# A change to a kernel

A Trainium2 kernel in raw Bass. Each change is traced through the code before it is run; then its result is given, and at the end why.

## The inputs

The reference program's inputs, by name, type and shape:

~~~text
x: float32 [8, 128, 256]
ctx_2048: float32 [8, 128, 256]
mask_Bx1x2048_fk1: float32 [8, 1, 256]
mask_BxS2_bk0: bool [8, 128]
L0_xattn_Wq: float32 [128, 128]
L0_xattn_bq: float32 [128]
L0_xattn_Wk: float32 [128, 128]
L0_xattn_bk: float32 [128]
L0_xattn_Wv: float32 [128, 128]
L0_xattn_bv: float32 [128]
L0_ffn_gate_w: float32 [256, 8]
L0_ffn_gate_b: float32 [8]
L0_ffn_w1: float32 [8, 256, 1024]
L0_ffn_b1: float32 [8, 1024]
L0_ffn_w2: float32 [8, 1024, 256]
L0_ffn_b2: float32 [8, 256]
L1_xattn_context_lens: int32 [1]
L1_xattn_Wq: float32 [256, 256]
L1_xattn_bq: float32 [256]
L1_xattn_gq: float32 [256]
L1_xattn_Wk: float32 [256, 256]
L1_xattn_bk: float32 [256]
L1_xattn_gk: float32 [256]
L1_xattn_Wv: float32 [256, 256]
L1_xattn_bv: float32 [256]
L1_xattn_Wk_img: float32 [256, 256]
L1_xattn_bk_img: float32 [256]
L1_xattn_gk_img: float32 [256]
L1_xattn_Wv_img: float32 [256, 256]
L1_xattn_bv_img: float32 [256]
L1_xattn_Wo: float32 [256, 256]
L1_xattn_bo: float32 [256]
L1_ffn_W1: float32 [1024, 256]
L1_ffn_b1: float32 [1024]
L1_ffn_W2: float32 [256, 1024]
L1_ffn_b2: float32 [256]
L1_ffn_s_act1: float32 [1]
L1_ffn_s_act2: float32 [1]
L2_xattn_Wq: float32 [256, 2048]
L2_xattn_Wk: float32 [256, 2048]
L2_xattn_Wv: float32 [256, 2048]
L2_xattn_Wo: float32 [2048, 256]
L2_ffn_W: float32 [256, 256]
L2_ffn_b: float32 [256]
L2_ffn_lora_A: float32 [8, 16, 256]
L2_ffn_lora_B: float32 [8, 256, 16]
L2_ffn_gate_w: float32 [8, 256]
L2_ffn_gate_b: float32 [8]
L3_ffn_attn_norm_w: float32 [256]
L3_ffn_q_w: float32 [2048, 256]
L3_ffn_k_w: float32 [512, 256]
L3_ffn_v_w: float32 [512, 256]
L3_ffn_o_w: float32 [256, 2048]
L3_ffn_q_norm_w: float32 [128]
L3_ffn_k_norm_w: float32 [128]
L3_ffn_ffn_norm_w: float32 [256]
L3_ffn_gate_w: float32 [8, 256]
L3_ffn_wg: float32 [8, 176, 256]
L3_ffn_wu: float32 [8, 176, 256]
L3_ffn_wd: float32 [8, 256, 176]
~~~

## The kernel

This version passes the check below. Parts that the changes do not touch are left out, as marked.

~~~python
from contextlib import ExitStack
import numpy as np
import concourse.bass as bass
from concourse import mybir
# ... lines 5 to 10 stand in the diff
B, T, D = 8, 128, 256
NT = B * T
KD = D // 128
NE = 8
H = 16
NEG = 1.0e6
F0 = 1024
FC = F0 // 128
# ... lines 19 to 23 left out
LN_FIRST = B
class Arena:
    def __init__(self, base):
        self.base, self.at = base, 0
    def view(self, shape, dtype=F32):
# ... lines 29 to 34 left out
            flat = flat.bitcast(dtype)
        if len(shape) == 2:
            return flat
        names = "abcdef"[:len(shape) - 1]
        return flat.rearrange(f"p ({' '.join(names)}) -> p {' '.join(names)}",
                              **dict(zip(names, shape[1:])))
# ... lines 41 to 47 stand in the diff
    ex = ExitStack()
    with ex:
        def sb(name, shape, dt=F32):
            return ex.enter_context(nc.sbuf_tensor(name, shape, dt))
        def sem(name):
            return ex.enter_context(nc.semaphore(name))
        P = ex.enter_context(nc.psum_tensor("P", [128, 8, 512], F32))
        X = sb("X", [128, B, D])
        XN = sb("XN", [128, B, D])
        XNT = sb("XNT", [128, KD, NT + T])
        CX = sb("CX", [128, B, D])
        CT = sb("CT", [128, KD, NT + T])
        idf = sb("idf", [128, 128])
        idb = sb("idb", [128, 128], BF16)
        ones = sb("ones", [128, 128])
# ... lines 63 to 67 left out
        big1 = sb("big1", [128, 16384])
        big2 = sb("big2", [128, 10240])
        big3 = sb("big3", [128, 10800])
        small = sb("small", [128, 4400])
        sm = Arena(small)
        ld_x, ld_c, ld_id = sem("ld_x"), sem("ld_c"), sem("ld_id")
        cst_p, cst_v = sem("cst_p"), sem("cst_v")
        ln_st, ln_mv, ln_ve, ln_rs, xn_ready = map(
            sem, ("ln_st", "ln_mv", "ln_ve", "ln_rs", "xn_ready"))
        tb_pe, tb_ev = sem("tb_pe"), sem("tb_ev")
        g_step, g_exp = sem("g_step"), sem("g_exp")
        def wait_alone(eng, signal, value):
            if not isinstance(value, int):
                eng.compute_val(value)
                eng.wait_ge(ld_id, 16)
            eng.wait_ge(signal, value)
        def ln_stats(dve, call, u, b, final=None):
            if final:
                wait_alone(dve, *final)
            dve.bn_stats(lstat[:, u, :], X[:, b, :]).then_inc(ln_st, 1)
            wait_alone(dve, ln_st, call + 1)
            dve.bn_aggr(lmv[:, u, :], lstat[:, u, :]).then_inc(ln_mv, 1)
            dve.wait_ge(ln_mv, call + 1)
            dve.tensor_scalar(lve[:, u, :], lmv[:, u, 1:2], EPS_LN, None, ALU.add).then_inc(ln_ve, 1)
        def ln_apply(dve, call, u, b):
            dve.wait_ge(ln_rs, call + 1)
            dve.tensor_scalar(XN[:, b, :], X[:, b, :], lmv[:, u, 0:1], lrs[:, u, :],
                              ALU.subtract, ALU.mult).then_inc(xn_ready, 1)
        def ln_rsqrt(pool, call, u):
            pool.wait_ge(ln_ve, call + 1)
            pool.tensor_tensor(lrs[:, u, :], lve[:, u, :], mhalf[:, 0:1], ALU.pow).then_inc(ln_rs, 1)
        def transposes_pe(pe, s, src):
            for b in range(B):
                pe.wait_ge(xn_ready, B * s + b + 1)
# ... lines 102 to 150 left out
        a_stk = [[sem(f"a_stk{p}{half}") for half in range(2)] for p in range(2)]
        a_ld0, a_ldv, a_qb, a_ve, a_ab, a_free = map(sem, ("a_ld0", "a_ldv", "a_qb", "a_ve", "a_ab", "a_free"))
        def s0_loads(sp):
# ... lines 154 to 157 left out
            sp.dma_start(X[:, 0:2, :], x_cbt[:, 0:2, :]).then_inc(a_ld0, 16)
            for dst, src in ((wqT, a_wqT), (wkT, a_wkT), (bqk[:, 0:1], a_bq), (bqk[:, 1:2], a_bk),
                             (CX[:, 0:2, :], ctx_cbt[:, 0:2, :]), (TMf[:, 0:2 * D], rows(mask_row[:, 0:2 * D]))):
                sp.dma_start(dst, src).then_inc(a_ld, 16)
            sp.dma_start(idf[:, :], ident).then_inc(ld_id, 16)
            sp.wait_ge(a_one, 1)
            sp.dma_start(SCR1, onerow).then_inc(a_exd, 16)
            sp.wait_ge(a_exs, 12)
            sp.dma_start(SCRE[:, 0], exq).then_inc(a_exd, 16)
            sp.dma_start(SCRE[:, 1], exk).then_inc(a_exd, 16)
            sp.dma_start(X[:, 2:8, :], x_cbt[:, 2:8, :]).then_inc(ld_x, 16)
            sp.dma_start(CX[:, 2:8, :], ctx_cbt[:, 2:8, :]).then_inc(ld_c, 16)
            for dst, src in ((wvT, a_wvT), (bvb, rows(a_bv)), (tmT, maskT), (selm, a_sel),
                             (TMf[:, 2 * D:], rows(mask_row[:, 2 * D:]))):
                sp.dma_start(dst, src).then_inc(a_ldv, 16)
            sp.dma_start(CT[:, :, 0:NT], ctxT.rearrange("(k p) n -> p k n", p=128)).then_inc(ld_c, 16)
            sp.wait_ge(a_exd, 48)
        def s0_stack(sp, n, half):
# ... lines 176 to 180 left out
            for i in range(3):
                q = SCR[n, i, 0].rearrange("(d h) t -> d (h t)", h=H)[:, cols]
                k = SCR[n, :, 1].rearrange("j (d h) t -> d j (h t)", h=H)[:, :, cols]
                sp.dma_start(QS[p][24 * i:24 * i + 24, h0:h0 + 8, :].rearrange("p h t -> p (h t)"),
                             q.rearrange("d (a n) -> d a n", a=1).broadcast_to([8, 3, 8 * D])).then_inc(done, 16)
                sp.dma_start(KS[p][24 * i:24 * i + 24, h0:h0 + 8, :].rearrange("p h t -> p (h t)"), k).then_inc(done, 16)
            for e, S in enumerate((QS, KS)):
                sp.dma_start(S[p][72:90, h0:h0 + 8, :], SCRE[n, e].rearrange("r (a t) -> r a t", a=1)
                             .broadcast_to([18, 8, D])).then_inc(done, 16)
        def s0_sp(sp):
            def split_out(n):
                sp.wait_ge(a_parts, n + 1)
                sp.dma_start(SCR[n].rearrange("i a c t -> c (i a) t"),
                             parts.rearrange("p i a t -> p (i a) t")).then_inc(a_scr, 16)
                sp.wait_ge(a_scr, 16 * (n + 1))
            def max_rows(n):
                sp.wait_ge(a_mtc, n + 1)
                for i in range(3):
                    sp.dma_start(QS[n % 2][90 + i:91 + i, :, :].rearrange("p h t -> p (h t)"),
                                 mTs[32 * i:32 * i + 32, :]).then_inc(a_mrow, 16)
# ... lines 201 to 203 left out
            for p in range(2):
                sp.dma_start(KS[p][90:93, :, :].rearrange("p h t -> p (h t)"), SCR1).then_inc(a_exd, 16)
            sp.wait_ge(a_exd, 80)
# ... lines 207 to 211 left out
            max_rows(0)
            for n in range(1, B):
                if n + 1 < B:
                    s0_stack(sp, n + 1, 0)
                if n + 2 < B:
                    split_out(n + 2)
# ... lines 218 to 225 stand in the diff
                if n == 0:
                    pe.wait_ge(a_ld, 96)
                else:
                    pe.wait_ge(a_qb, n)
                if n == 2:
                    pe.wait_ge(ld_c, 32)
# ... lines 232 to 242 left out
            def scores(n, h):
                if h % 8 == 0:
                    pe.wait_ge(a_stk[n % 2][h // 8], 128 * (n // 2) + 128)
# ... lines 246 to 251 left out
            def turned(n, h):
                if h == 0:
                    pe.wait_ge(a_mrow, 48 * n + 48)
                if n == 0 and h == 0:
                    pe.wait_ge(a_exd, 80)
                if n > 0 or h > 1:
                    pe.wait_ge(a_e, H * n + h - 1)
                for c in range(2):
                    t = pe.matmul(P[:, 2 + h % 2, c * D:c * D + D], KS[n % 2][0:93, h, c * 128:c * 128 + 128],
                                  QS[n % 2][0:93, h, :], start=True, stop=True)
                t.then_inc(a_p2, 1)
            def weigh(n, q):
                if q == 0:
                    pe.wait_ge(a_vp, n + 1)
# ... lines 266 to 276 left out
            def place(n):
                pe.wait_ge(a_ab, n + 1)
                if n > 0:
                    pe.wait_ge(a_o, n)
# ... lines 281 to 284 left out
                t.then_inc(a_ot, 1)
# ... lines 286 to 363 left out
        def s0_dve(dve):
            def finish(m, h):
                call = LN_FIRST + m
# ... lines 367 to 443 left out
        def s0_pool(pool):
            def split(n):
                pool.wait_ge(a_qb, n + 1)
                if n == 0:
                    pool.wait_ge(a_ld, 96)
                else:
                    pool.wait_ge(a_scr, 16 * n)
                if n == 2:
                    pool.wait_ge(a_ldv, 80)
                pool.tensor_tensor(qkf, qkb, TM[:, n:n + 1, :].broadcast_to([128, 2, D]), ALU.mult).then_inc(a_qkf, 1)
                pool.wait_ge(a_qkf, n + 1)
                pool.tensor_copy(parts[:, 0], qkf).then_inc(a_p, 1)
                pool.wait_ge(a_p, 3 * n + 1)
                pool.tensor_tensor(qkr, qkf, parts[:, 0], ALU.subtract).then_inc(a_p, 1)
                pool.wait_ge(a_p, 3 * n + 2)
                pool.tensor_copy(parts[:, 1], qkr).then_inc(a_p, 1)
                pool.wait_ge(a_p, 3 * n + 3)
                pool.tensor_tensor(parts[:, 2], qkr, parts[:, 1], ALU.subtract).then_inc(a_parts, 1)
            def scale(m):
                pool.wait_ge(a_rz, m + 1)
                pool.tensor_tensor(Rz, Rz, TM[:, m, :], ALU.mult).then_inc(a_rt, 1)
            def values(n):
# ... lines 466 to 468 left out
                if n == 0:
                    pool.wait_ge(a_zero, 2)
                    pool.wait_ge(a_ldv, 80)
                pool.tensor_tensor(Vt, Vt, bvb.rearrange("p (a d) -> p a d", a=1).broadcast_to([128, 2, 128]),
                                   ALU.add).then_inc(a_cc, 1)
                pool.wait_ge(a_cc, n + 1)
# ... lines 475 to 480 left out
                t.then_inc(a_vp, 1)
# ... lines 482 to 486 left out
            split(1)
            for n in range(B + 2):
                if n >= 2:
                    scale(n - 2)
                    ln_rsqrt(pool, LN_FIRST + n - 2, 0)
                if n < B:
# ... lines 493 to 502 stand in the diff
        LG = sm.view([128, B, NE])
        comb = sm.view([128, B, NE])
        ccomb = sm.view([128, 2, B])
        ge = sm.view([128, B, NE])
        gt = [sm.view([128, B * NE, NE]) for _ in range(2)]
        low = sm.view([128, NE * NE])
# ... lines 509 to 518 stand in the diff
                ins.then_inc(g_step, 1)
                dve.wait_ge(g_step, k[0])
            def over_e(v):
                return v.rearrange("p (b a) -> p b a", a=1).broadcast_to([128, B, NE])
            step(dve.tensor_reduce(gm[:, 0], LG, AX.X, ALU.max))
            step(dve.tensor_tensor(ge, LG, over_e(gm[:, 0]), ALU.subtract))
# ... lines 525 to 528 left out
            for b in range(B):
                o = other[:, b:b + 1, :].broadcast_to([128, NE, NE])
                for g, op in ((0, ALU.is_gt), (1, ALU.is_equal)):
                    t = dve.tensor_tensor(gt[g][:, b * NE:b * NE + NE, :], o, mine[:, b * NE:b * NE + NE, :], op)
            step(t)
            step(dve.tensor_tensor(gt[1].rearrange("p (b e) f -> p b (e f)", b=B),
                                   gt[1].rearrange("p (b e) f -> p b (e f)", b=B),
# ... lines 536 to 544 stand in the diff
            step(dve.tensor_tensor(gm[:, 1], gm[:, 1], gm[:, 2], ALU.add))
            step(dve.reciprocal(gm[:, 3], gm[:, 1]))
            step(dve.tensor_tensor(comb, comb, over_e(gm[:, 3]), ALU.mult))
        def gates_act(act, c):
            act.wait_ge(g_step, 14 * c + 2)
            act.activation(ge, ge, ACT.Exp).then_inc(g_exp, 1)
        def logits_pe(pe, c, weights, loaded, pe_done, act_done, turned):
            pe.wait_ge(loaded[0], loaded[1])
            for t in range(2):
                pe.wait_ge(tb_ev, B * (c - 1) + 4 * t + 4)
                for k in range(KD):
                    m = pe.matmul(P[0:NE, 2 + t, :], weights[:, k, :], XNT[:, k, 512 * t:512 * t + 512],
                                  start=(k == 0), stop=(k == KD - 1))
                m.then_inc(pe_done, 1)
            for b in range(B):
                pe.wait_ge(act_done, b // 4 + 1)
                m = pe.transpose(P[:, 4, b * NE:b * NE + NE], lgT[:, b * T:b * T + T], idf[0:NE, 0:NE])
            m.then_inc(turned, 1)
        def logits_act(act, pe_done, act_done):
            for t in range(2):
                act.wait_ge(pe_done, t + 1)
                act.activation(lgT[:, 512 * t:512 * t + 512], P[0:NE, 2 + t, :], ACT.Copy).then_inc(act_done, 1)
        def s1_sp0(sp):
# ... lines 568 to 687 stand in the diff
        def pairs(eng, steps):
            with eng.Fori(0, B // 2) as i:
                for step in steps:
                    for u in range(2):
                        step(u, 2 * i + u)
        def mine(n, k=1, j=None):
            return k * (n + 2) + (k if j is None else j)
        def before(n, k=1, j=None):
# ... lines 696 to 721 left out
        c_m = [sm.view([128, H]) for _ in range(2)]
        c_rzt = [sm.view([128, H]) for _ in range(2)]
        c_sst, c_vet, c_rst = (sm.view([128, 2, 2]) for _ in range(3))
        (c_ld, c_cur, c_pj, c_qkf, c_v, c_ss, c_ve, c_rs, c_qkn, c_tr, c_qkT, c_kbd, c_s, c_mx, c_sub, c_exp,
         c_t, c_PT, c_pv, c_rz, c_o, c_ot, c_oT, c_y, c_yb, c_x) = (
            sem("c_" + n) for n in ("ld cur pj qkf v ss ve rs qkn tr qkT kbd s mx sub exp t PT pv rz o ot oT y yb x"
# ... lines 728 to 733 stand in the diff
                sp.dma_start(dst, src).then_inc(c_ld, 16)
            for dst, src in ((d_w1f, d_w1.rearrange("(k p) f -> p k f", p=128)),
                             (d_w2f, d_w2.rearrange("(f p) d -> p f d", p=128))):
                sp.dma_start(dst, src).then_inc(d_ld, 16)
        def heads8(u, c):
            return P[:, 4 * u + 2:4 * u + 4, :].rearrange("p a (h t) -> p (a h) t", t=T)
        def s2_pe(pe):
# ... lines 741 to 744 left out
            def project(u, n):
                pe.wait_ge(c_cur, mine(n))
# ... lines 747 to 754 left out
            def turn(u, n):
                pe.wait_ge(c_qkn, mine(n))
                for j in range(4):
                    m = pe.transpose(P[:, 4 * u, j * T:j * T + T],
                                     c_qn[u][:, j // 2, j % 2 * 128:j % 2 * 128 + 128], idf[:, :])
                m.then_inc(c_tr, 1)
            def scores(c):
                def step(u, n):
                    pe.wait_ge(c_kbd, mine(n, 2, c + 1))
                    if c == 0:
                        pe.wait_ge(c_PT, before2(n, u))
                    else:
                        pe.wait_ge(c_sub, mine2(n, u, 1))
                    for a in range(2):
                        m = pe.matmul(P[:, 4 * u + 2 + a, :], c_qT[u][:, c, :],
                                      c_kb[u][:, c, 4 * a:4 * a + 4, :], start=True, stop=True)
                    m.then_inc(c_s, 1)
                return step
            def turn_probs(c):
                def step(u, n):
                    pe.wait_ge(c_exp, mine2(n, u, c + 1))
                    if c == 0:
                        pe.wait_ge(c_sub, mine2(n, u, 2))
                    else:
                        pe.wait_ge(c_PT, mine2(n, u, 1))
                    for h in range(8):
                        m = pe.transpose(heads8(u, c)[:, h, :], c_sc[u][:, 8 * c + h, :], idf[:, :])
                    m.then_inc(c_t, 1)
# ... lines 783 to 803 left out
        def s2_dve(dve):
# ... lines 805 to 810 left out
            def bias(u, n):
# ... lines 812 to 835 left out
                def step(u, n):
                    dve.wait_ge(c_s, mine2(n, u, c + 1))
                    mx = c_m[u][:, 8 * c:8 * c + 8]
                    dve.tensor_reduce(mx, heads8(u, c), AX.X, ALU.max).then_inc(c_mx, 1)
                    dve.wait_ge(c_mx, mine2(n, u, c + 1))
                    dve.wait_ge(c_t, before2(n, u))
                    dve.tensor_tensor(c_sc[u][:, 8 * c:8 * c + 8, :], heads8(u, c),
                                      mx.rearrange("p (h a) -> p h a", a=1).broadcast_to([128, 8, T]),
                                      ALU.subtract).then_inc(c_sub, 1)
# ... lines 845 to 883 left out
                def step(u, n):
                    act.wait_ge(c_sub, mine2(n, u, c + 1))
                    h = c_sc[u][:, 8 * c:8 * c + 8, :]
                    act.activation(h, h, ACT.Exp, scale=0.25).then_inc(c_exp, 1)
                return step
            def copy_probs(c):
                def step(u, n):
                    act.wait_ge(c_t, mine2(n, u, c + 1))
                    act.wait_ge(c_pv, before(n))
                    act.activation(c_pt[u][:, 8 * c:8 * c + 8, :], heads8(u, c), ACT.Copy).then_inc(c_PT, 1)
# ... lines 894 to 899 left out
            def step(u, n):
                wait_alone(pool, sem_used, before(n))
                pool.tensor_copy(xt[u], XNT[:, :, bass.ds(n * T, T)])
                pool.tensor_copy(ct[u], CT[:, :, bass.ds(n * T, T)]).then_inc(sem_cur, 1)
# ... lines 904 to 937 left out
        def s3_dve(dve):
            k = [0]
            def step(ins):
                k[0] += 1
                ins.then_inc(d_st, 1)
                dve.wait_ge(d_st, k[0])
# ... lines 944 to 967 left out
            def bias(b, inv, scale, a, r, m, s):
# ... lines 969 to 1205 left out
        def s5_pe(pe):
# ... lines 1207 to 1217 left out
            def turn(u, n):
                pe.wait_ge(f_c, mine(n))
                pe.wait_ge(f_T, before(n))
                pe.transpose(P[:, u, 0:128], f_xc[u], idf[:, :]).then_inc(f_t, 1)
# ... lines 1222 to 1289 left out
        def s6_pe(pe):
# ... lines 1291 to 1300 left out
            def turn(u, n):
                pe.wait_ge(m_pn, mine(n))
                pe.wait_ge(m_T, before(n))
                pe.transpose(P[:, 2 + u, 0:T], m_t[u], idf[:, :]).then_inc(m_tr, 1)
# ... lines 1305 to 1322 left out
        def s6_dve(dve):
# ... lines 1324 to 1331 left out
            def mask_mul(u, n):
                dve.wait_ge(m_sc, mine(n))
                dve.wait_ge(m_exp, before(n))
                dve.scalar_tensor_tensor(out=m_s[u], in0=P[:, 4 + u, 0:T], scalar=1.0 / 16.0,
                                         in1=m_mul[:, bass.ds(n * T, T)], op0=ALU.mult, op1=ALU.mult).then_inc(m_a, 1)
            def mask_add(u, n):
                dve.wait_ge(m_a, mine(n))
                dve.tensor_tensor(m_s[u], m_s[u], m_add[:, bass.ds(n * T, T)], ALU.add).then_inc(m_b, 1)
            def maximum(u, n):
                dve.wait_ge(m_b, mine(n))
                dve.tensor_reduce(m_mx[u], m_s[u], AX.X, ALU.max, negate=True).then_inc(m_max, 1)
# ... lines 1343 to 1345 left out
            def valid(u, n):
                dve.wait_ge(m_rz, mine(n))
                dve.tensor_tensor(m_r[u], m_r[u], m_val[:, bass.ds(n, 1)], ALU.mult).then_inc(m_rv, 1)
# ... lines 1349 to 1351 left out
            def add(u, n):
                dve.wait_ge(m_y, mine(n))
                dve.tensor_tensor(slot_of(X, n), slot_of(X, n), P[:, 6 + u, 0:D], ALU.add).then_inc(m_x, 1)
# ... lines 1355 to 1358 left out
        def s6_pool(pool):
            pool.sem_inc(m_cur, 2)
            pool.wait_ge(tb_ev, 6 * B)
            def get(u, n):
                wait_alone(pool, m_sc, before(n))
                pool.tensor_copy(m_xt[u], XNT[:, :, bass.ds(n * T, T)]).then_inc(m_cur, 1)
# ... lines 1365 to 1384 left out
        h_pq, h_pkv, h_qt, h_kt, h_s, h_t, h_pv, h_y, i_lg, i_lt, i_up, i_dn = pe_again = (
            a_qk, a_p1, a_p2, a_pv, a_v, a_mt, a_ot, c_pj, c_tr, c_s, c_t, c_pv)
        (h_tab, h_h2, h_r1, h_qrd, h_k1, h_k2, h_krd, h_vs, h_max, h_bias, h_rz, h_pn, h_oT, h_hid, h_x,
         i_LG, i_a, i_acc) = dve_again = (
            a_zero, a_one, a_max, a_m, a_x, a_mp, a_mtc, a_exs, a_free, a_rz, a_o, a_tmq, c_qkf, c_v, c_qkn,
            c_kbd, c_mx, c_sub)
# ... lines 1391 to 1397 stand in the diff
                eng.sem_clear(s)
        def s7_sp(sp):
            for dst, src in ((h_an, rows(h_norm)), (h_fn, rows(i_norm)), (h_qw, rows(h_qn)), (h_kw, rows(h_kn)),
                             (h_c, h_cos), (h_sn, h_sin), (h_ca, causal)):
                sp.dma_start(dst, src).then_inc(h_lt, 16)
            sp.wait_ge(xn_ready, 6 * B)
            for dst, src in ((h_wks, h_wk), (h_wvs, h_wv), (h_wqs, h_wq)):
                sp.dma_start(dst, src.rearrange("(k p) n -> p k n", p=128)).then_inc(h_ld, 16)
            sp.dma_start(h_wos, h_wo.rearrange("(h p) d -> p h d", p=128)).then_inc(h_ld, 16)
        def s7_pe(pe):
            for signal in (h_pq, h_pkv, h_qt, h_kt, h_s, h_t, h_pv, h_y):
                pe.sem_inc(signal, 1)
# ... lines 1410 to 1428 left out
            def turn(bank, src, done):
                for j in range(4):
                    t = pe.transpose(P[:, bank, j * T:j * T + T], src[:, j, :], idf[:, :])
                t.then_inc(done, 1)
# ... lines 1433 to 1550 left out
        def s7_dve(dve):
# ... lines 1552 to 1565 left out
            def rotate(bank, C, S, done):
                src = P[:, bank, :].rearrange("p (j d) -> p j d", j=4)
# ... lines 1568 to 1690 left out
        def s8_pe(pe):
            transposes_pe(pe, 8, XN)
            logits_pe(pe, 8, i_gs, (i_ld, 16), i_lg, i_lgT, i_lt)
            def up(r, q, u):
                for c in range(2):
                    if not (isinstance(r, int) and r == 0):
                        pe.wait_ge(i_a, 2 * r + c - 1)
                    for bank, w in ((c, i_wgs), (2 + c, i_wus)):
                        for k in range(KD):
                            m = pe.matmul(P[:, bank, :], w[u][:, k, 128 * c:128 * c + 128],
                                          XNT[:, k, 512 * (q % 2):512 * (q % 2) + 512], start=(k == 0),
                                          stop=(k == KD - 1))
                    m.then_inc(i_up, 1)
            def down(r, q):
                for t in range(4):
                    pe.wait_ge(i_acc, B + 4 * r + t - 1)
                    for c in range(2):
                        if t == 0:
                            pe.wait_ge(i_a, 2 * r + c + 1)
                        m = pe.matmul(P[:, 6 + t % 2, 0:D], i_as[q % 2][c][:, t * T:t * T + T], i_wds[q // 2][:, c, :],
                                      start=(c == 0), stop=(c == 1))
                    m.then_inc(i_dn, 1)
# ... lines 1713 to 1715 left out
            def body(i, last):
                for q in range(4):
                    r = 4 * i + q
                    if not (last and q == 3):
                        if q == 1:
                            pe.wait_ge(i_w[1], 64 * i + 64)
                        if q == 3:
                            pe.wait_ge(i_w[0], 64 * i + 128)
                        up(r + 1, (q + 1) % 4, (q + 1) % 4 // 2)
                    down(r, q)
            experts(pe, body)
        def s8_act(act):
# ... lines 1728 to 1730 left out
            def body(i, last):
                for q in range(4):
                    r = 4 * i + q
                    for c in range(2):
                        act.wait_ge(i_up, 2 * r + c + 1)
                        act.activation(i_si[c], P[:, c, :], ACT.Silu).then_inc(i_sl, 1)
            experts(act, body)
        def s8_dve(dve):
# ... lines 1739 to 1748 left out
            def body(i, last):
# ... lines 1750 to 1769 left out
        def s8_pool(pool):
            pool.wait_ge(g_step, 42)
            def body(i, last):
                for u in range(2):
                    wait_alone(pool, i_acc, 16 * i + 8 * u + 1)
                    pool.tensor_copy(ccomb[:, u, :], comb[:, :, bass.ds(2 * i + u, 1)].rearrange("p b a -> p (b a)")
                                     if not isinstance(i, int) else comb[:, :, 2 * i + u]).then_inc(i_cc, 1)
# ... lines 1777 to 1779 left out
        def _(sp):
# ... lines 1781 to 1791 left out
            for half in range(2):
                sp.wait_ge(i_acc, B + 60 + 4 * half)
                sp.dma_start(out[4 * half:4 * half + 4].rearrange("b c t -> c b t"),
                             X[:, 4 * half:4 * half + 4, :]).then_inc(ld_x, 16)
            sp.wait_ge(ld_x, 48)
        @block.gpsimd
        def _(pool):
            pool.memset(mhalf[:, :], -0.5).then_inc(cst_p, 1)
            pool.memset(ones[:, :], 1.0).then_inc(cst_p, 1)
# ... lines 1801 to 1825 left out
        def _(dve):
            dve.wait_ge(a_ld0, 16)
            ln_stats(dve, 0, 0, 0)
            ln_stats(dve, 1, 1, 1)
            ln_apply(dve, 0, 0, 0)
            ln_apply(dve, 1, 1, 1)
            s0_masks(dve)
            dve.wait_ge(ld_x, 16)
            for b in range(2, B):
                ln_stats(dve, b, b % 2, b)
# ... lines 1836 to 1841 stand in the diff
            dve.tensor_copy(idb[:, :], idf[:, :]).then_inc(cst_v, 1)
            s0_dve(dve)
            s1_dve(dve)
            s2_dve(dve)
            s3_dve(dve)
            s4_dve(dve)
# ... lines 1848 to 1864 left out
def _layout(i):
# ... lines 1866 to 1868 left out
    row = lambda v: c(v.reshape(1, -1))
    f = {k: np.asarray(v) for k, v in i.items()}
    m = f["mask_Bx1x2048_fk1"]
    sel = np.zeros((128, 4, 128), np.float32)
# ... lines 1873 to 1879 left out
    ang = np.outer(t, freq.astype(np.float32)).astype(np.float32)
    cos, sin = np.cos(ang), np.sin(ang)
    wT = lambda w: c(w.T)
    out = {
        "x": f["x"], "ctx": f["ctx_2048"], "ctxT": c(f["ctx_2048"].reshape(NT, D).T),
        "mask": c(m.reshape(B, D)), "maskT": c(m.reshape(B, 2, 128).transpose(2, 0, 1)),
# ... lines 1886 to 1893 stand in the diff
        "c_bv": row(f["L1_xattn_bv_img"]), "c_wo": f["L1_xattn_Wo"], "c_bo": row(f["L1_xattn_bo"]),
        "head16": np.repeat(np.eye(8, dtype=np.float32), 16, 0),
        "d_w1": wT(f["L1_ffn_W1"]), "d_b1": col(f["L1_ffn_b1"]), "d_w2": wT(f["L1_ffn_W2"]), "d_b2": row(f["L1_ffn_b2"]),
        "d_s1": row(f["L1_ffn_s_act1"]), "d_s2": row(f["L1_ffn_s_act2"]),
        "e_wq": f["L2_xattn_Wq"], "e_wk": f["L2_xattn_Wk"], "e_wv": f["L2_xattn_Wv"], "e_wo": f["L2_xattn_Wo"],
        "f_w": c(np.concatenate([f["L2_ffn_W"].T, f["L2_ffn_lora_A"].reshape(128, D).T, f["L2_ffn_gate_w"].T], 1)),
# ... lines 1900 to 1924 left out
~~~

## The check

Each version is built for the chip and then run in the instruction-level simulator with its race detector on. The run must end, and the outputs must be finite and agree with the reference within bounds. A version can fail by a data race, a semaphore race, a deadlock, NaN or inf, wrong values, a read of memory that it has not written, or a refusal by the build. The simulator fills memory that was never written with NaN and refuses most reads of bytes that still belong to an earlier tile.

## Change 1, to the kernel above

~~~diff
--- before.py
+++ after.py
@@ -5,6 +5,8 @@
 F32 = mybir.dt.float32
 BF16 = mybir.dt.bfloat16
 U8 = mybir.dt.uint8
+U32 = mybir.dt.uint32
+I32 = mybir.dt.int32
 ALU = mybir.AluOpType
 ACT = mybir.ActivationFunctionType
 AX = mybir.AxisListType
@@ -41,7 +43,7 @@
 def rows(ap, n=128):
     return ap.broadcast_to([n, ap.shape[-1]])
 def build(nc, x, ctx, ctxT, mask, maskT, kvmask, a_wqT, a_wkT, a_wvT, a_bq, a_bk, a_bv, a_sel,
-          b_gate, b_gateb, b_w1, b_b1, b_w2, b_b2, c_w, c_bqk, c_gqk, c_bv, c_wo, c_bo, head16,
+          b_gate, b_gateb, b_w1, b_w2, b_b2, b_upper, b_steps, c_w, c_bqk, c_gqk, c_bv, c_wo, c_bo, head16,
           d_w1, d_b1, d_w2, d_b2, d_s1, d_s2, e_wq, e_wk, e_wv, e_wo,
           f_w, f_bias, f_lb, h_norm, h_wq, h_wk, h_wv, h_wo, h_qn, h_kn, h_cos, h_sin,
           i_norm, i_gate, i_wg, i_wu, i_wd, ident, lower, causal, out):
@@ -218,8 +220,8 @@
                 max_rows(n)
                 if n + 1 < B:
                     s0_stack(sp, n + 1, 1)
-                if n in (2, 4):
-                    s1_weights(sp, n // 2 - 1, n // 2 - 1)
+                if n == 4:
+                    s1_clear(sp)
         def s0_pe(pe):
             def project(n):
                 pe.wait_ge(xn_ready, n + 1)
@@ -493,10 +495,16 @@
                     values(n)
                 if n + 2 < B:
                     split(n + 2)
-        w1s = [big1[:, 2048 * u:2048 * u + 2048].rearrange("p (k f) -> p k f", k=KD) for u in range(2)]
-        w2s = [big1[:, 4096 + 2048 * u:6144 + 2048 * u].rearrange("p (f d) -> p f d", f=FC) for u in range(2)]
-        hT = [big1[:, 8192 + 4096 * u:12288 + 4096 * u].rearrange("p (f t) -> p f t", f=FC) for u in range(2)]
-        b1s = [sm.view([128, FC]) for _ in range(2)]
+        zero = big1[:, 0:D]
+        NB = 2 * NT // 128 + NE - 1
+        w1x = [big1[:, 2056 * u:2056 * u + 2056] for u in range(3)]
+        w2x = [big1[:, 6168 + 2048 * u:8216 + 2048 * u].rearrange("p (f d) -> p f d", f=FC) for u in range(3)]
+        hT = [big1[:, 12312 + 1024 * u:13336 + 1024 * u].rearrange("p (f t) -> p f t", f=FC) for u in range(2)]
+        GA, GB = (big1[:, 2048 * u:2048 * u + 2048].rearrange("p (b d) -> p b d", b=B) for u in range(2))
+        b2a = Arena(big2)
+        xg = [b2a.view([128, D]) for _ in range(4)]
+        xgT = [b2a.view([128, KD, 128]) for _ in range(2)]
+        ysb = [b2a.view([128, D]) for _ in range(NB)]
         gw = sm.view([128, KD, NE])
         gbb = sm.view([128, NE])
         lgT = big3[0:NE, 0:NT]
@@ -509,10 +517,28 @@
         gm = sm.view([128, 4, B])
         combT = big3[0:NE, NT:2 * NT]
         b2w = big3[0:NE, 2 * NT:2 * NT + D]
-        (b_ld, b_lg, b_lgT, b_lt, b_LG, b_cT, b_cTs, b_up, b_h, b_dn, b_acc, b_cc) = (
-            sem("b_" + n) for n in "ld lg lgT lt LG cT cTs up h dn acc cc".split())
-        b_w = [sem("b_w0"), sem("b_w1")]
-        def gates(dve, c, on_exp, with_all):
+        upper = b2a.view([128, 128])
+        steps = b2a.view([128, NE + NB])
+        sel, posm, hit = (b2a.view([128, B, NE]) for _ in range(3))
+        nb8, lowb = (b2a.view([128, NE, NE]) for _ in range(2))
+        nb, base = b2a.view([128, NE]), b2a.view([128, NE])
+        pA, pS, pB, wA, wB = (b2a.view([128, B]) for _ in range(5))
+        iA, iB = (b2a.view([128, B]).bitcast(U32) for _ in range(2))
+        ends = b2a.view([1, NB, NE])
+        ebf = b2a.view([1, NB])
+        eb = b2a.view([1, NB]).bitcast(I32)
+        XG = nc.dram_tensor("moe_x", (NB * 128, D), F32, kind="Internal").ap()
+        YG = nc.dram_tensor("moe_y", (NB * 128, D), F32, kind="Internal").ap()
+        (b_ld, b_lg, b_lgT, b_lt, b_LG, b_cT, b_cTs, b_up, b_h, b_dn, b_acc) = (
+            sem("b_" + n) for n in "ld lg lgT lt LG cT cTs up h dn acc".split())
+        b_w = [sem("b_w0"), sem("b_w1"), sem("b_w2")]
+        b_rank, b_tr, b_pos, b_y, b_xt = a_mt, a_ot, a_m, a_o, a_x
+        RANK0, TR0, POS0, Y0, XT0 = B, B, 3 * B, B, B
+        b_sc = a_scr
+        b_xg, XG0 = [a_stk[0][0], a_stk[0][1], a_stk[1][0], a_stk[1][1]], 128 * (B // 2)
+        b_ys, YS0 = a_mrow, 48 * B
+        b_ga = (a_ld, a_msk, a_exd, a_ld0)
+        def gates(dve, c, on_exp, with_all, chosen=None):
             k = [14 * c]
             def step(ins):
                 k[0] += 1
@@ -536,9 +562,10 @@
                                    low.rearrange("p (a n) -> p a n", a=1).broadcast_to([128, B, NE * NE]), ALU.mult))
             step(dve.tensor_tensor(gt[0], gt[0], gt[1], ALU.add))
             cf = comb.rearrange("p b e -> p (b e)")
+            best = comb if chosen is None else chosen
             step(dve.tensor_reduce(cf, gt[0], AX.X, ALU.add))
-            step(dve.tensor_scalar(cf, cf, 1.5, None, ALU.is_lt))
-            step(dve.tensor_tensor(comb, comb, ge, ALU.mult))
+            step(dve.tensor_scalar(best.rearrange("p b e -> p (b e)"), cf, 1.5, None, ALU.is_lt))
+            step(dve.tensor_tensor(comb, best, ge, ALU.mult))
             step(dve.tensor_reduce(gm[:, 1], comb, AX.X, ALU.add))
             step(dve.tensor_reduce(gm[:, 2], ge, AX.X, ALU.add))
             step(dve.tensor_scalar(gm[:, 2], gm[:, 2], 1e-9 if with_all else 0.0, None, ALU.mult))
@@ -568,120 +595,209 @@
             for dst, src in ((gw, b_gate.rearrange("(k p) e -> p k e", p=128)), (gbb, rows(b_gateb)),
                              (low, rows(lower))):
                 sp.dma_start(dst, src).then_inc(b_ld, 16)
-        def s1_weights(sp, u, e):
-            sp.dma_start(w1s[u], b_w1[e].rearrange("(k p) f -> p k f", p=128)).then_inc(b_w[u], 16)
-            sp.dma_start(w2s[u], b_w2[e].rearrange("(f p) d -> p f d", p=128)).then_inc(b_w[u], 16)
-            sp.dma_start(b1s[u], b_b1[e]).then_inc(b_w[u], 16)
+        def s1_clear(sp):
+            sp.wait_ge(a_zero, 3)
+            sp.dma_start(XG.rearrange("(j p) d -> p j d", p=128),
+                         zero.rearrange("p (a d) -> p a d", a=1).broadcast_to([128, NB, D])).then_inc(a_exd, 16)
         def s1_sp(sp):
-            sp.wait_ge(xn_ready, 2 * B)
-            sp.dma_start(b2w, b_b2).then_inc(b_ld, 16)
-            with sp.Fori(0, 3) as i:
-                for u in range(2):
-                    wait_alone(sp, b_dn, B + 16 * i + 8 * u + 8)
-                    s1_weights(sp, u, 2 * i + 2 + u)
+            def weights1(j, e):
+                sp.dma_start(w1x[j % 3], b_w1[bass.ds(e, 1)].rearrange("a p n -> p (a n)")).then_inc(b_w[j % 3], 16)
+            def weights2(j, e):
+                sp.dma_start(w2x[j % 3], b_w2[bass.ds(e, 1)].rearrange("a p (f d) -> p (a f) d", f=FC)).then_inc(
+                    b_w[j % 3], 16)
+            def block_in(j):
+                if j >= 4:
+                    sp.wait_ge(b_tr, TR0 + j - 3)
+                sp.dma_start(xg[j % 4], XG[128 * j:128 * j + 128, :]).then_inc(b_xg[j % 4], 16)
+            sp.wait_ge(b_pos, POS0 + 8)
+            e = [sp.value_load(eb[0:1, j:j + 1], min_val=0, max_val=NE - 1) for j in range(NB)]
+            for j in range(3):
+                weights1(j, e[j])
+                weights2(j, e[j])
+            sp.wait_ge(b_pos, POS0 + 9)
+            sp.wait_ge(b_sc, 16 * 16)
+            for j in range(4):
+                block_in(j)
+            for j in range(NB):
+                if j + 3 < NB:
+                    sp.wait_ge(b_h, FC * (j + 1))
+                    weights1(j + 3, e[j + 3])
+                if j + 4 < NB:
+                    block_in(j + 4)
+                if j + 3 < NB:
+                    sp.wait_ge(b_dn, B + j + 1)
+                    weights2(j + 3, e[j + 3])
+                sp.wait_ge(b_y, Y0 + j + 1)
+                sp.dma_start(YG[128 * j:128 * j + 128, :], ysb[j]).then_inc(b_ys, 16)
         def experts(eng, body):
             with eng.Fori(0, 3) as i:
                 body(i, False)
             body(3, True)
         def s1_pe(pe):
             transposes_pe(pe, 1, XN)
-            logits_pe(pe, 1, gw, (b_ld, 64), b_lg, b_lgT, b_lt)
+            logits_pe(pe, 1, gw, (b_ld, 96), b_lg, b_lgT, b_lt)
+            pe.wait_ge(g_step, 7)
+            seen = sel.rearrange("p b e -> p (b e)")
+            pe.matmul(P[:, 7, 0:B * NE], upper, seen, start=True, stop=False)
+            for b in range(B - 1):
+                m = pe.matmul(P[:, 7, NE * b + NE:B * NE].rearrange("p (b e) -> p b e", e=NE), ones[:, :],
+                              sel[:, b:b + 1, :].broadcast_to([128, B - 1 - b, NE]), start=False, stop=(b == B - 2))
+            for b in range(B):
+                m = pe.matmul(P[:, 6, 0:NE], ones[:, :], sel[:, b, :], start=(b == 0), stop=(b == B - 1))
+            m.then_inc(b_rank, 1)
             pe.wait_ge(g_step, 14)
             for b in range(B):
-                m = pe.transpose(P[0:NE, 5 + b // 4, b % 4 * T:b % 4 * T + T], comb[:, b, :], idf[:, :])
+                m = pe.transpose(P[0:NE, 5 - b // 4, b % 4 * T:b % 4 * T + T], comb[:, b, :], idf[:, :])
             m.then_inc(b_cT, 1)
             pe.wait_ge(b_cTs, 1)
             for b in range(B):
                 if b >= 2:
                     pe.wait_ge(b_acc, b - 1)
                 pe.matmul(P[:, 2 + b % 2, 0:D], combT[:, b * T:b * T + T], b2w, start=True, stop=True).then_inc(b_dn, 1)
-            def up(r, q, e_u):
+            def turn(j):
+                pe.wait_ge(b_xg[j % 4], XG0 + 16 * (j // 4) + 16)
+                if j >= 2:
+                    pe.wait_ge(b_xt, XT0 + j - 1)
+                for k in range(KD):
+                    m = pe.transpose(P[:, 4 + j % 2, k * 128:k * 128 + 128], xg[j % 4][:, k * 128:k * 128 + 128], idf[:, :])
+                m.then_inc(b_tr, 1)
+            def up(j):
+                pe.wait_ge(b_w[j % 3], 32 * (j // 3) + 32)
+                pe.wait_ge(b_xt, XT0 + j + 1)
+                if j == 0:
+                    pe.wait_ge(b_cTs, 1)
+                if j >= 2:
+                    pe.wait_ge(b_h, FC * (j - 1))
                 for f in range(FC):
-                    if not (isinstance(r, int) and r == 0 and f < 2):
-                        pe.wait_ge(b_h, 8 * r + f - 1)
                     for k in range(KD):
-                        m = pe.matmul(P[:, f % 2, :], w1s[e_u][:, k, f * 128:f * 128 + 128],
-                                      XNT[:, k, 512 * (q % 2):512 * (q % 2) + 512], start=(k == 0), stop=(k == KD - 1))
+                        m = pe.matmul(P[:, 2 * (j % 2) + f // 4, f % 4 * 128:f % 4 * 128 + 128],
+                                      w1x[j % 3][:, k * F0 + f * 128:k * F0 + f * 128 + 128], xgT[j % 2][:, k, :],
+                                      start=(k == 0), stop=(k == KD - 1))
                     m.then_inc(b_up, 1)
-            def down(r, q):
-                for t in range(4):
-                    pe.wait_ge(b_acc, B + 4 * r + t - 1)
-                    for f in range(FC):
-                        if t == 0:
-                            pe.wait_ge(b_h, 8 * r + f + 1)
-                        m = pe.matmul(P[:, 6 + t % 2, 0:D], hT[q % 2][:, f, t * T:t * T + T], w2s[q // 2][:, f, :],
-                                      start=(f == 0), stop=(f == FC - 1))
-                    m.then_inc(b_dn, 1)
-            pe.wait_ge(b_w[0], 48)
-            up(0, 0, 0)
-            def body(i, last):
-                for q in range(4):
-                    r = 4 * i + q
-                    if not (last and q == 3):
-                        if q == 1:
-                            pe.wait_ge(b_w[1], 48 * i + 48)
-                        if q == 3:
-                            pe.wait_ge(b_w[0], 48 * i + 96)
-                        up(r + 1, (q + 1) % 4, (q + 1) % 4 // 2)
-                    down(r, q)
-            experts(pe, body)
+            def down(j):
+                if j == 0:
+                    pe.wait_ge(b_pos, POS0 + 5)
+                if j >= 2:
+                    pe.wait_ge(b_y, Y0 + j - 1)
+                for f in range(FC):
+                    pe.wait_ge(b_h, FC * j + f + 1)
+                    m = pe.matmul(P[:, 6 + j % 2, 0:D], hT[j % 2][:, f, :], w2x[j % 3][:, f, :],
+                                  start=(f == 0), stop=(f == FC - 1))
+                m.then_inc(b_dn, 1)
+            pe.wait_ge(b_acc, B)
+            turn(0)
+            turn(1)
+            up(0)
+            for j in range(NB):
+                if j + 2 < NB:
+                    turn(j + 2)
+                if j + 1 < NB:
+                    up(j + 1)
+                down(j)
         def s1_act(act):
             transposes_act(act, 1)
             logits_act(act, b_lg, b_lgT)
             gates_act(act, 0)
             act.wait_ge(b_cT, 1)
-            act.activation(combT.rearrange("e (a t) -> e a t", a=2), P[0:NE, 5:7, :], ACT.Copy).then_inc(b_cTs, 1)
-            def body(i, last):
-                for q in range(4):
-                    r = 4 * i + q
-                    for f in range(FC):
-                        act.wait_ge(b_up, 8 * r + f + 1)
-                        if f == 0:
-                            act.wait_ge(b_dn, B + 4 * r - 4)
-                        act.activation(hT[q % 2][:, f, :], P[:, f % 2, :], ACT.Gelu_apprx_tanh,
-                                       bias=b1s[q // 2][:, f:f + 1]).then_inc(b_h, 1)
-            experts(act, body)
+            for half in range(2):
+                t = act.activation(combT[:, 512 * half:512 * half + 512], P[0:NE, 5 - half, :], ACT.Copy)
+            t.then_inc(b_cTs, 1)
+            for j in range(NB):
+                for f in range(FC):
+                    if f % 4 == 0:
+                        act.wait_ge(b_up, FC * j + f + 4)
+                    if f == 0 and j >= 2:
+                        act.wait_ge(b_dn, B + j - 1)
+                    act.activation(hT[j % 2][:, f, :], P[:, 2 * (j % 2) + f // 4, f % 4 * 128:f % 4 * 128 + 128],
+                                   ACT.Gelu_apprx_tanh, bias=w1x[j % 3][:, 2 * F0 + f:2 * F0 + f + 1]).then_inc(b_h, 1)
         def s1_dve(dve):
             dve.wait_ge(b_lt, 1)
-            dve.wait_ge(b_ld, 64)
+            dve.wait_ge(b_ld, 96)
             dve.tensor_tensor(LG, P[:, 4, 0:B * NE].rearrange("p (b e) -> p b e", b=B),
                               gbb.rearrange("p (a e) -> p a e", a=1).broadcast_to([128, B, NE]), ALU.add).then_inc(b_LG, 1)
             dve.wait_ge(b_LG, 1)
-            gates(dve, 0, True, False)
+            gates(dve, 0, True, False, sel)
+            k = [POS0]
+            def step(ins):
+                k[0] += 1
+                ins.then_inc(b_pos, 1)
+                dve.wait_ge(b_pos, k[0])
+            def over_b(v):
+                return v.rearrange("p (b a) -> p b a", a=1).broadcast_to([128, B, NE])
+            def over_e(v):
+                return v.rearrange("p (a e) -> p a e", a=1).broadcast_to([v.shape[0], B, NE])
+            dve.wait_ge(b_rank, RANK0 + 1)
+            dve.wait_ge(b_ld, 96)
+            step(dve.tensor_tensor(nb8, P[:, 6, 0:NE].rearrange("p (e a) -> p e a", a=1).broadcast_to([128, NE, NE]),
+                                   over_e(steps[:, 0:NE]), ALU.is_gt))
+            step(dve.tensor_reduce(nb, nb8, AX.X, ALU.add))
+            step(dve.tensor_tensor(lowb, low.rearrange("p (e f) -> p e f", e=NE), over_e(nb), ALU.mult))
+            step(dve.tensor_reduce(base, lowb, AX.X, ALU.add))
+            dve.tensor_tensor(nb, nb, base, ALU.add)
+            step(dve.scalar_tensor_tensor(out=posm, in0=over_e(base), scalar=128.0,
+                                          in1=P[:, 7, 0:B * NE].rearrange("p (b e) -> p b e", b=B),
+                                          op0=ALU.mult, op1=ALU.add))
+            dve.tensor_tensor(ends, nb[0:1].rearrange("p (a e) -> p a e", a=1).broadcast_to([1, NB, NE]),
+                              steps[0:1, NE:NE + NB].rearrange("p (j a) -> p j a", a=1).broadcast_to([1, NB, NE]),
+                              ALU.is_le)
+            step(dve.tensor_tensor(posm, posm, sel, ALU.mult))
+            dve.tensor_reduce(ebf, ends, AX.X, ALU.add)
+            dve.tensor_reduce(pS, posm, AX.X, ALU.add)
+            step(dve.tensor_reduce(pA, posm, AX.X, ALU.max))
+            dve.tensor_copy(iA, pA)
+            dve.tensor_tensor(pB, pS, pA, ALU.subtract)
+            step(dve.tensor_scalar(eb, ebf, float(NE - 1), None, ALU.min))
+            step(dve.tensor_copy(iB, pB))
+            for p, w in ((pA, wA), (pB, wB)):
+                step(dve.tensor_tensor(hit, posm, over_b(p), ALU.is_equal))
+                step(dve.tensor_tensor(hit, hit, comb, ALU.mult))
+                step(dve.tensor_reduce(w, hit, AX.X, ALU.add))
             for b in range(B):
                 dve.wait_ge(b_dn, b + 1)
                 dve.tensor_tensor(X[:, b, :], X[:, b, :], P[:, 2 + b % 2, 0:D], ALU.add).then_inc(b_acc, 1)
-            def body(i, last):
-                for q in range(4):
-                    r = 4 * i + q
-                    for t in range(4):
-                        tile = 4 * (q % 2) + t
-                        dve.wait_ge(b_dn, B + 4 * r + t + 1)
-                        if t == 0:
-                            dve.wait_ge(b_cc, 2 * i + q // 2 + 1)
-                            dve.wait_ge(b_acc, B + 4 * r)
-                        dve.scalar_tensor_tensor(out=X[:, tile, :], in0=P[:, 6 + t % 2, 0:D],
-                                                 scalar=ccomb[:, q // 2, tile:tile + 1], in1=X[:, tile, :],
-                                                 op0=ALU.mult, op1=ALU.add).then_inc(b_acc, 1)
-            experts(dve, body)
-            dve.wait_ge(b_acc, B + 64)
-            close_stage(dve, 1)
-        def s1_pool(pool):
-            pool.wait_ge(g_step, 14)
-            def body(i, last):
-                for u in range(2):
-                    wait_alone(pool, b_acc, 16 * i + 8 * u + 1)
-                    pool.tensor_copy(ccomb[:, u, :], comb[:, :, bass.ds(2 * i + u, 1)].rearrange("p b a -> p (b a)")
-                                     if not isinstance(i, int) else comb[:, :, 2 * i + u]).then_inc(b_cc, 1)
-            experts(pool, body)
-            close_stage_pool(pool, 1)
-        def close_stage(dve, s):
+            def turned(j):
+                dve.wait_ge(b_tr, TR0 + j + 1)
+                if j >= 2:
+                    dve.wait_ge(b_up, FC * (j - 1))
+                dve.tensor_copy(xgT[j % 2].rearrange("p k t -> p (k t)"), P[:, 4 + j % 2, 0:D]).then_inc(b_xt, 1)
+            turned(0)
+            turned(1)
+            for j in range(NB):
+                if j + 2 < NB:
+                    turned(j + 2)
+                dve.wait_ge(b_dn, B + j + 1)
+                dve.tensor_copy(ysb[j], P[:, 6 + j % 2, 0:D]).then_inc(b_y, 1)
             for b in range(B):
-                call = LN_FIRST + B * s + b
-                ln_stats(dve, call, b % 2, b)
+                dve.wait_ge(b_ga[b // 2], 64)
+                dve.scalar_tensor_tensor(out=X[:, b, :], in0=GA[:, b, :], scalar=wA[:, b:b + 1], in1=X[:, b, :],
+                                         op0=ALU.mult, op1=ALU.add).then_inc(b_acc, 1)
+                dve.wait_ge(b_acc, B + 2 * b + 1)
+                dve.scalar_tensor_tensor(out=X[:, b, :], in0=GB[:, b, :], scalar=wB[:, b:b + 1], in1=X[:, b, :],
+                                         op0=ALU.mult, op1=ALU.add).then_inc(b_acc, 1)
+                call = LN_FIRST + B + b
+                ln_stats(dve, call, b % 2, b, (b_acc, B + 2 * b + 2))
                 if b > 0:
                     ln_apply(dve, call - 1, (b - 1) % 2, b - 1)
-            ln_apply(dve, LN_FIRST + B * s + B - 1, (B - 1) % 2, B - 1)
+            ln_apply(dve, LN_FIRST + 2 * B - 1, (B - 1) % 2, B - 1)
+        def s1_pool(pool):
+            pool.wait_ge(b_pos, POS0 + 9)
+            pool.wait_ge(a_exd, 96)
+            for signal in (b_sc, *b_ga):
+                pool.sem_clear(signal)
+            for b in range(B):
+                for i in (iA, iB):
+                    pool.indirect_dma_start(XG, bass.IndirectOffsetOnAxis(ap=i[:, b:b + 1], axis=0),
+                                            XN[:, b, :], None).then_inc(b_sc, 16)
+            pool.wait_ge(b_ys, YS0 + 16 * NB)
+            for b in range(B):
+                signal = b_ga[b // 2]
+                for i, G in ((iA, GA), (iB, GB)):
+                    pool.indirect_dma_start(G[:, b, :], None, YG,
+                                            bass.IndirectOffsetOnAxis(ap=i[:, b:b + 1], axis=0)).then_inc(signal, 16)
+                if b >= 3:
+                    ln_rsqrt(pool, LN_FIRST + B + b - 3, (b - 3) % 2)
+            for b in range(B - 3, B):
+                ln_rsqrt(pool, LN_FIRST + B + b, b % 2)
         def close_stage_pool(pool, s):
             for b in range(B):
                 ln_rsqrt(pool, LN_FIRST + B * s + b, b % 2)
@@ -728,6 +844,8 @@
                                     "").split())
         def s2_sp(sp):
             sp.wait_ge(xn_ready, 2 * B)
+            for dst, src in ((b2w, b_b2), (upper, b_upper), (steps, rows(b_steps))):
+                sp.dma_start(dst, src).then_inc(b_ld, 16)
             for dst, src in ((cw, c_w.rearrange("(k p) n -> p k n", p=128)),
                              (cwo, c_wo.rearrange("(k p) n -> p k n", p=128)), (cbqk, rows(c_bqk)),
                              (cgqk, rows(c_gqk)), (cbv, rows(c_bv)), (cbo, rows(c_bo)), (hm, head16)):
@@ -1391,7 +1509,7 @@
         h_qss, h_kss, h_qT, h_kT, h_exp, h_PT, h_yss, i_lgT, i_sl = act_again = (
             a_e, c_ss, c_qkT, c_exp, c_PT, c_oT, b_lgT, b_cTs, b_h)
         h_cA, h_cB, h_qve, h_rqs, h_kve, h_rks, h_yve, h_yrs, i_cc = pool_again = (
-            a_qkf, a_vp, a_p, a_parts, a_cc, c_cur, c_ve, c_rs, b_cc)
+            a_qkf, a_vp, a_p, a_parts, a_cc, c_cur, c_ve, c_rs, a_rt)
         h_ld, h_lt, h_s0, h_v0, h_r0, i_ld, i_z = map(sem, ("h_ld", "h_lt", "h_s0", "h_v0", "h_r0", "i_ld", "i_z"))
         def again(eng, sems):
             for s in sems:
@@ -1836,6 +1954,7 @@
                 if b > 2:
                     ln_apply(dve, b - 1, (b - 1) % 2, b - 1)
             ln_apply(dve, B - 1, (B - 1) % 2, B - 1)
+            dve.memset(big1[:, 0:D], 0.0).then_inc(a_zero, 1)
             dve.memset(XNT[:, :, NT:], 0.0)
             dve.memset(CT[:, :, NT:], 0.0)
             dve.wait_ge(ld_id, 16)
@@ -1886,8 +2005,13 @@
         "kvmask": c(f["mask_BxS2_bk0"]).reshape(1, NT),
         "a_wqT": c(f["L0_xattn_Wq"][dh].T), "a_wkT": c(f["L0_xattn_Wk"][dh].T), "a_wvT": wT(f["L0_xattn_Wv"]),
         "a_sel": sel, "a_bq": col(f["L0_xattn_bq"][dh]), "a_bk": col(f["L0_xattn_bk"][dh]), "a_bv": row(f["L0_xattn_bv"]),
-        "b_gate": f["L0_ffn_gate_w"], "b_gateb": row(f["L0_ffn_gate_b"]), "b_w1": f["L0_ffn_w1"],
-        "b_b1": c(f["L0_ffn_b1"].reshape(NE, FC, 128).transpose(0, 2, 1)), "b_w2": f["L0_ffn_w2"], "b_b2": f["L0_ffn_b2"],
+        "b_gate": f["L0_ffn_gate_w"], "b_gateb": row(f["L0_ffn_gate_b"]),
+        "b_w1": c(np.concatenate([
+            f["L0_ffn_w1"].reshape(NE, KD, 128, F0).transpose(0, 2, 1, 3).reshape(NE, 128, KD * F0),
+            f["L0_ffn_b1"].reshape(NE, FC, 128).transpose(0, 2, 1)], 2)),
+        "b_w2": c(f["L0_ffn_w2"].reshape(NE, FC, 128, D).transpose(0, 2, 1, 3).reshape(NE, 128, FC * D)),
+        "b_b2": f["L0_ffn_b2"], "b_upper": np.triu(np.ones((128, 128), np.float32), 1),
+        "b_steps": row(np.concatenate([128.0 * np.arange(NE), np.arange(2 * NT // 128 + NE - 1)]).astype(np.float32)),
         "c_w": c(np.concatenate([f["L1_xattn_Wq"], f["L1_xattn_Wk_img"], f["L1_xattn_Wv_img"]], 1)),
         "c_bqk": row(np.concatenate([f["L1_xattn_bq"], f["L1_xattn_bk_img"]])),
         "c_gqk": row(np.concatenate([f["L1_xattn_gq"], f["L1_xattn_gk_img"]])),
~~~

### Trace

1. Hunks in order.
 - U32 and I32 added; `build` drops `b_b1` and gains `b_upper`, `b_steps`.
 - Stage 0 SP: weight prefetch at n=2,4 replaced by `s1_clear` at n=4.
 - Buffers: `w1x`, `w2x`, `hT`, `GA`, `GB`, `zero` in big1; `xg`, `xgT`, `ysb` and index tiles in big2; DRAM XG, YG; stage 0 semaphores reused.
 - `gates` gains `chosen`.
 - s1 on SP, PE, ACT, DVE and Pool rewritten as a sorted expert dispatch; `close_stage` removed.
 - s2_sp loads b2w, upper, steps.
 - `i_cc` becomes `a_rt`; DVE memsets big1[:, 0:D]; the host layout is repacked.

2. Space. big1: 3·2056 = 6168, +3·2048 = 12312, +2·1024 = 14360 of 16384. big2: 4·256+2·256+23·256 = 7424, +128+31, +192+128+16+40+16+184+46 = 8205 of 10240. Both fit. Where stage 2's other preloads lie is left out.

3. Host layout. `b_w1` rows hold 2·1024 weights then 8 biases; the bias index `2 * F0 + f` and the slice `k * F0 + f * 128` match. `b_steps` has 8+23 = 31 entries, as `steps` has.

4. Ranks. Counting back from 14, `best` is g_step 7, so PE's `g_step, 7` sees a finished `sel`. In bank 7, `upper` is strict (i > p) and opens columns 0:64; for b=0 the ones matmul adds to 8:64, for b=6 to 56:64. One `start=True` covers that bank; bank 6 holds its own group. By the Trainium skill, a matmul without the first flag adds where that first one set bits. Correct.

5. Positions. `nb` is ceil(count/128), `base` the exclusive sum, at most 16+7 = 23 blocks. If one of a token's positions is 0, unselected entries also equal 0, but `hit` is multiplied by `comb`, zero there. Weights are right. Steps: nb8 1, nb 2, lowb 3, base 4, posm 5, masked 6, pA 7, eb 8, iB 9. SP's POS0+8 gives eb; Pool's POS0+9 gives iA and iB; PE's POS0+5 frees banks 6 and 7. The unstepped `nb` add is followed by a stepped posm on the same FIFO engine before `ends` reads it. Closed.

6. Semaphore starting values. a_stk: 8 DMAs of 16 per n, 4 trips, 512 = XG0. a_mrow 48·8 = YS0. a_ot and a_o end at 8. The totals of a_m, a_x and a_mt are not printed. `b_ld`: 48 from s1_sp0 plus 48 from s2_sp = 96; this needs s2_sp to be called ahead of s1_sp on SP, and that call order is left out.

7. Ring of blocks. j=0: turn(2) waits XT0+1, up(1), down(0). j=10: `block_in(14)` waits TR0+11, transpose 10 done, slot 2 free; `weights1(13)` waits b_h 88, so ACT has finished the bias of w1x[1]; `weights2(13)` waits B+11. j=22: only down and the store remain. up(j) for j≥2 waits b_h 8(j-1), so banks 2(j%2) and +1 are drained. ACT waits until all four f of a bank are written (`FC * j + f + 4`), so no bank collision. b_w[j%3] at 32(j//3)+32 needs both loads, and the next pair is not issued before b_h says j is done. No cycle.

8. Clears. a_ld stands at 96 before Pool clears it, and DVE waits for 64. Can DVE pass early? It arrives only after b_dn B+23, which needs SP's `b_sc, 16 * 16`, which needs scatters issued after the clears. Ordered. SP's b_sc wait: a_scr holds 128 before the clear, under 256, and the new increments follow the clear in Pool's order. Not met early.

9. Gathers. GA and GB cover big1 0:4096, over w1x[0], w1x[1]. Pool waits YS0+16·23, so every store, copy and down precedes. b_ga 64 is four gathers. At b=3 Pool's rsqrt(0) needs b_ga[0], gathers 0 and 1, already issued. rsqrt(2) at b=5 needs 2 and 3. No deadlock.

10. The zero source. DVE writes `big1[:, 0:D]` and increments a_zero; SP waits 3, then `sp.dma_start(XG..., zero...)` with a_exd +16. a_exd: 16+32+32+16 = 96. Who waits 96? Only Pool: `pool.wait_ge(a_exd, 96)`. That orders the zero writes to XG before the scatters. The source tile, though, is `big1[:, 0:256]`, and `w1x[0]` is `big1[:, 0:2056]`. Which wait stands between this read and `weights1(0, e[0])`?

11. SP's path from s1_clear to weights1(0): stage 0 trips 5 to 7, with a_scr, a_mtc and stack work; then `sp.wait_ge(b_pos, POS0 + 8)`, which comes from DVE, whose chain is gates, ranks and b_ld. None of the printed lines there waits for a_exd to reach 96. Pool's 96 reaches SP only through `b_sc, 16 * 16`, which SP takes after the first three weight loads. So the load into w1x[0] and the read of zero have no semaphore between them.

12. Does the shared queue close it? Both go through SP over 128 partitions. The Trainium skill says a later descriptor's completion on one engine's queue implies the earlier one finished reading, but that nothing orders DMAs across the 16 engines and that the completion semaphore is the ordering an author has. In time the zero read is issued far earlier, so values would almost surely be right; a detector that counts only waits would report the pair, while one that takes a queue as ordered would not.

13. Remaining. a_zero's two earlier increments are not printed, so whether the new one disturbs Pool's `a_zero, 2` cannot be read. The 23 `value_load` results live at once on SP are a lesser build risk.

14. Forecast. The arithmetic, ring, banks and clears hold. The open place is the zero tile read by `s1_clear` against `weights1(0)` into the same bytes: no printed wait joins them. A data race is the likeliest failure, with a pass close behind if the queue counts as order.

Verdict before the run: it fails with a data race (chance of passing: 45 in 100).

### Result

The version passed the check. It also gave the right result on a Trainium2 chip.

## Why change 1 passed

A near version produced NaN or inf:

~~~text
NonfiniteError: moe_x has 30208 nan elements, 92.1875%
~~~

From that version to this one:

~~~diff
--- before.py
+++ after.py
@@ -221,4 +221,6 @@
                 if n + 1 < B:
                     s0_stack(sp, n + 1, 1)
+                if n == 4:
+                    s1_clear(sp)
         def s0_pe(pe):
             def project(n):
@@ -494,4 +496,5 @@
                 if n + 2 < B:
                     split(n + 2)
+        zero = big1[:, 0:D]
         NB = 2 * NT // 128 + NE - 1
         w1x = [big1[:, 2056 * u:2056 * u + 2056] for u in range(3)]
@@ -593,4 +596,8 @@
                              (low, rows(lower))):
                 sp.dma_start(dst, src).then_inc(b_ld, 16)
+        def s1_clear(sp):
+            sp.wait_ge(a_zero, 3)
+            sp.dma_start(XG.rearrange("(j p) d -> p j d", p=128),
+                         zero.rearrange("p (a d) -> p a d", a=1).broadcast_to([128, NB, D])).then_inc(a_exd, 16)
         def s1_sp(sp):
             def weights1(j, e):
@@ -614,5 +621,5 @@
             for j in range(NB):
                 if j + 3 < NB:
-                    sp.wait_ge(b_up, FC * (j + 1))
+                    sp.wait_ge(b_h, FC * (j + 1))
                     weights1(j + 3, e[j + 3])
                 if j + 4 < NB:
@@ -670,5 +677,5 @@
             def down(j):
                 if j == 0:
-                    pe.wait_ge(b_pos, POS0 + 4)
+                    pe.wait_ge(b_pos, POS0 + 5)
                 if j >= 2:
                     pe.wait_ge(b_y, Y0 + j - 1)
@@ -698,5 +705,6 @@
             for j in range(NB):
                 for f in range(FC):
-                    act.wait_ge(b_up, FC * j + f + 1)
+                    if f % 4 == 0:
+                        act.wait_ge(b_up, FC * j + f + 4)
                     if f == 0 and j >= 2:
                         act.wait_ge(b_dn, B + j - 1)
@@ -774,4 +782,5 @@
         def s1_pool(pool):
             pool.wait_ge(b_pos, POS0 + 9)
+            pool.wait_ge(a_exd, 96)
             for signal in (b_sc, *b_ga):
                 pool.sem_clear(signal)
@@ -1946,4 +1955,5 @@
                     ln_apply(dve, b - 1, (b - 1) % 2, b - 1)
             ln_apply(dve, B - 1, (B - 1) % 2, B - 1)
+            dve.memset(big1[:, 0:D], 0.0).then_inc(a_zero, 1)
             dve.memset(XNT[:, :, NT:], 0.0)
             dve.memset(CT[:, :, NT:], 0.0)
~~~

A sorted dispatch leaves padding rows: the scatters write 2048 rows of XG, while `XG[128 * j:128 * j + 128, :]` reads all 23 · 128 = 2944. The near version had no writer for the rest. Its message fits a read of one block: 30208 / 0.921875 = 32768 = 128 · 256, and 30208 / 256 = 118 rows unwritten, 10 written; which block is not named.

Here `s1_clear` writes zeros to every XG row from `zero`, after `sp.wait_ge(a_zero, 3)`. `pool.wait_ge(a_exd, 96)` (16 + 32 + 32 + 16) keeps the scatters behind it, and SP reads blocks only after `b_sc` reaches 256.

The reuse of `zero` by `w1x[0]` is also ordered. `upper` and `steps` are issued on SP after the clear; DVE waits `b_ld, 96` before the `b_pos` steps that release `weights1(0, e[0])`. The Trainium skill, on DMA, says a semaphore increment is a strongly ordered write, landing after every earlier write of that engine. A 128-partition load uses all 16 engines, so 96 implies that the clear's writes, and so its reads, are finished. How the checker itself orders the pair is not shown.

The trace in hindsight. Steps 11 and 12 went wrong. Step 11 said "the load into w1x[0] and the read of zero have no semaphore between them", after naming b_ld in the very chain. It looked for a wait on `a_exd` only and assumed that no other count could stand for the clear. Step 6 had already put 48 of b_ld's 96 in s2_sp, issued after `s1_clear`; the strongly ordered increment of `upper` on all 16 engines closes the pair. `split_out(7)`, in trip 5 after the clear, makes SP wait `a_scr` 128 and likely points the same way. Step 12 cited the per-engine queue order, the lack of order among the 16 engines and the completion semaphore, but did not ask whether a later DMA's awaited count covers the clear. Step 14 repeated the error in "no printed wait joins them".

Step 10 rightly closed clear against scatter, but no step asked who writes the padding rows that each block read takes in. Steps 2 to 9 recount correctly.

To carry over. When a dispatch reads whole padded blocks from DRAM, check that every row has an earlier writer and that the fill is ordered before the scatters. Before calling a reused DMA source unordered, check whether a later DMA's full count on the same queue and the same engines is awaited.
